# A change to a kernel

A Trainium2 kernel in raw Bass. Each change is traced through the code before it is run; then its result is given, and at the end why.

## The inputs

From the reference program:

~~~python
kernel_name = 'mk_flamingo_gated_d1_seqx_r4_4ac406'
~~~

The reference program's inputs, by name, type and shape:

~~~text
x: float32 [128, 128, 256]
ctx_1024: float32 [128, 128, 256]
fside_Bx16xSxS2_0: float32 [128, 16, 128, 128]
g_xattn: float32 [1]
g_ffn: float32 [1]
L0_xattn_Wq: float32 [256, 256]
L0_xattn_bq: float32 [256]
L0_xattn_Aq: float32 [8, 256]
L0_xattn_Bq: float32 [256, 8]
L0_xattn_Wk: float32 [256, 256]
L0_xattn_bk: float32 [256]
L0_xattn_Ak: float32 [8, 256]
L0_xattn_Bk: float32 [256, 8]
L0_xattn_Wv: float32 [256, 256]
L0_xattn_bv: float32 [256]
L0_xattn_Av: float32 [8, 256]
L0_xattn_Bv: float32 [256, 8]
L0_ffn_Wg: float32 [256, 8]
L0_ffn_bg: float32 [8]
L0_ffn_W1: float32 [8, 256, 256]
L0_ffn_b1: float32 [8, 256]
L0_ffn_W2: float32 [8, 256, 256]
L0_ffn_b2: float32 [8, 256]
~~~

## The kernel

This version passes the check below. Parts that the changes do not touch are left out, as marked.

~~~python
from contextlib import ExitStack
import concourse.bass as bass
from concourse import mybir
F32 = mybir.dt.float32
I32 = mybir.dt.int32
BF16 = mybir.dt.bfloat16
ALU = mybir.AluOpType
ACT = mybir.ActivationFunctionType
AX = mybir.AxisListType
P = 128
N = 128
HID = 256
KC = HID // P
HEADS = 16
D = HID // HEADS
RANK = 8
LORA = 16.0 / RANK
EXPERTS = 8
EPS = 1e-5
TOKENS = N * P
# ... lines 21 to 36 stand in the diff
STRIPS = P // STRIP
C_ID, C_TRI, C_ONE, C_RUN, C_BASE = 0, 128, 256, 384, 416
C_HALF = 448
C_ODD, C_EVEN = 449, 450
C_PART = 451
# ... lines 42 to 52 stand in the diff
    def slot(self, m):
        return self.k % m
    def n(self, mul=1, add=0):
        v = self.k * mul + add
        return self.i * (self.width * mul) + v
    def per(self, m, mul=1, add=0):
        v = (self.k // m) * mul + add
        return self.i * (self.width // m * mul) + v
    def minus(self, lag):
        return At(self.i, self.k - lag, self.width)
    def reached(self, least):
        return not isinstance(self.i, int) or self.i * self.width + self.k >= least
def run_steps(eng, first, last, width, loop_rounds, body, heads=None):
    a, b = loop_rounds
    for s in range(first, a * width):
        body(0, s)
    with eng.bass.Fori(a, b, engines=bass.OrderedEngineSet([eng.engine]), head_slot=heads) as i:
# ... lines 70 to 73 left out
def flamingo_block(nc, x, ctx_in, bias, g_xattn, g_ffn, wqT, bq, aq, bqT, wkT, bk, ak, bkT, wvT, bv, av, bvT,
                   wg, bg, w1, w2, b2, consts, ids_const, out):
    ctx = ExitStack()
    with ctx:
        def sb(name, shape, dt=F32):
            return ctx.enter_context(nc.sbuf_tensor(name, shape, dt))
        def sem(name):
            return ctx.enter_context(nc.semaphore(name))
        rows_dram = nc.dram_tensor("rows_dram", (DUMMY + FT, ROW), F32, kind="Internal").ap()
# ... lines 83 to 89 stand in the diff
        run_on = cst[:, C_RUN:C_RUN + 32]
        add_on = cst[:, C_ACC:C_ACC + 40]
        ebase = cst[:, C_BASE:C_BASE + 32].rearrange("p (j e) -> p j e", e=EXPERTS)
        W = {w: sb(f"w{w}", [P, KC, HID]) for w in "qkv"}
        A = {w: sb(f"a{w}", [RANK, HID]) for w in "qkv"}
        B = {w: sb(f"b{w}", [RANK, HID]) for w in "qkv"}
# ... lines 96 to 98 left out
        bv_all = sb("bv_all", [P, HID])
# ... lines 100 to 102 left out
        tg = sb("tg", [P, 2])
        x_sb = sb("x_sb", [P, 8, HID])
        CT = sb("CT", [P, 4, KC, 2 * P])
# ... lines 106 to 108 left out
        QT = sb("QT", [P, 2, KC, 2 * P])
# ... lines 110 to 112 left out
        OT = sb("OT", [P, HEADS // 4 * P])
        negmax = sb("negmax", [P, 2, HEADS])
        rden = sb("rden", [P, HEADS])
        x2n = sb("x2n", [P, 8, ROW])
        xn2, x2id = x2n[:, :, 0:HID], x2n[:, :, HID]
        ln = x2n[:, :, HID + 1:HID + 9].rearrange("p t (n c) -> p t n c", c=4)
        x2 = sb("x2", [P, 2, HID])
        x2T = sb("x2T", [P, 8, KC, P])
        LT = sb("LT", [P, P])
        wg_pad = sb("wg_pad", [P, KC, CELL])
        st, mv = sb("st", [P, 2, 6]), sb("mv", [P, 2, 2])
        ve = sb("ve", [P, 2])
# ... lines 125 to 131 stand in the diff
        CNT = [z.rearrange("p (e j) -> p j e", j=5) for z in SUMS]
        where = sb("where", [P, 4, EXPERTS])
        slot_f = sb("slot_f", [P, 4])
        slot_i = sb("slot_i", [P, 2, 4], I32)
        j256, j256_later = cst[:, C_ROW:C_ROW + 1], cst[:, C_LATER:C_LATER + 1]
# ... lines 137 to 146 stand in the diff
        tile_eb = sb("tile_eb", [P, 2])
        tail_i = sb("tail_i", [1, EXPERTS], I32)
        tile_tab = sb("tile_tab", [1, 2, P], I32)
        tile_e, tile_b = tile_tab[:, 0, :], tile_tab[:, 1, :]
        ids = sb("ids", [P, 8, HALVES], I32)
        xg = sb("xg", [P, 8, HALVES, ROW])
        w2_sb = CT[:].rearrange("p s c t -> p s (c t)")
        xgT = sb("xgT", [P, 2, KC, FT])
        hT = sb("hT", [P, 2, KC, FT])
        w1_sb = sb("w1_sb", [P, 4, KC * HID + KC])
        b2_all = sb("b2_all", [P, EXPERTS, HID])
        og = sb("og", [P, 2, HALVES, HID])
        x2g = QT[:]
        inv = sb("inv", [P, 8, HALVES])
        bank = [ctx.enter_context(nc.psum_tensor(f"bank{i}", [P, 512], F32)) for i in range(8)]
        b_s, b_t = bank[0:4], bank[4:6]
        b_x, b_o = bank[6], bank[7]
# ... lines 164 to 167 left out
        pos_ps = o_ps[:, 1:HEADS:4, D + 4:D + 4 + EXPERTS]
        cnt_ps = o_ps[:, 2, D + 4:D + 4 + EXPERTS]
        row_ps = [bank[1][0:1, 0:2 * P], b_o[0:1, P:3 * P]]
        def h_bank(t):
            return bank[2] if not t.reached(EARLY_H) else bank[2 + t.slot(2)]
        def y_bank(t):
            return bank[4] if not t.reached(EARLY_Y) else bank[6 + t.slot(2)]
        s_w, s_ab = {w: sem(f"s_w{w}") for w in "qkv"}, {w: sem(f"s_ab{w}") for w in "qkv"}
        s_cst, s_id, s_b, s_g, s_set, s_warm = (sem(t) for t in ("s_cst", "s_id", "s_b", "s_g", "s_set", "s_warm"))
# ... lines 177 to 183 stand in the diff
        st_ok, mv_ok = [sem(f"st_ok{i}") for i in range(2)], [sem(f"mv_ok{i}") for i in range(2)]
        ve_ok, rs_ok, xn_ok, xn2_ok = (sem(t) for t in ("ve_ok", "rs_ok", "xn_ok", "xn2_ok"))
        shift_ok = [sem(f"shift_ok{i}") for i in range(2)]
        xt_ready, xt_evac = sem("xt_ready"), sem("xt_evac")
        v_ready, v_evac = sem("v_ready"), sem("v_evac")
        q_ready, q_evac, k_ready, k_evac = sem("q_ready"), sem("q_evac"), sem("k_ready"), sem("k_evac")
        s_ready, s_used, max_ok, sub_ok = sem("s_ready"), sem("s_used"), sem("max_ok"), sem("sub_ok")
        tr_ready, pt_ready = sem("tr_ready"), sem("pt_ready")
        o_ready, y_ok = sem("o_ready"), sem("y_ok")
        ot_ready, ot_evac = sem("ot_ready"), sem("ot_evac")
        rden_ok, x2_ok = sem("rden_ok"), sem("x2_ok")
        x2_out = [sem(f"x2_out{i}") for i in range(8)]
        x2t_ready, x2t_evac = sem("x2t_ready"), sem("x2t_evac")
        l_ok, lmax_ok, best_ok, run_ok, oh_ok, cnt_ok = (
            sem(t) for t in ("l_ok", "lmax_ok", "best_ok", "run_ok", "oh_ok", "cnt_ok"))
        id_ok, xb_ok = sem("id_ok"), sem("xb_ok")
        lt_ready, lt_evac, s_wg = sem("lt_ready"), sem("lt_evac"), sem("s_wg")
        pos_ok, where_ok, slotf_ok, slot_ok = (sem(t) for t in ("pos_ok", "where_ok", "slotf_ok", "slot_ok"))
        s_tab0, s_tab, eb_ok, eb_ready, tab_ok = (
            sem(t) for t in ("s_tab0", "s_tab", "eb_ok", "eb_ready", "tab_ok"))
        w1_in = [sem(f"w1_in{i}") for i in range(4)]
        w2_in = [sem(f"w2_in{i}") for i in range(4)]
        ids_ok, inv_ok, x2g_ok, x2b_ok = (sem(t) for t in ("ids_ok", "inv_ok", "x2g_ok", "x2b_ok"))
        xg_in = [sem(f"xg_in{i}") for i in range(8)]
        gt_ready, gt_evac, h_ready, h_ok, y_ready, og_ok = (
            sem(t) for t in ("gt_ready", "gt_evac", "h_ready", "h_ok", "y_ready", "og_ok"))
        og_out = [sem(f"og_out{i}") for i in range(2)]
        SETUP_DMAS = 3
        FIRST_DMAS = 2
        WARM = 12
        SETUP_V, SETUP_W = 2, {"q": 4, "k": 5}
        SETUP_BANKS = 4, 5, 3
        x_seq = x.rearrange("(a n) s h -> n s (a h)", a=1)
# ... lines 217 to 223 stand in the diff
        def seq(i, k, lag):
            t = At(i, k - lag, U)
            if isinstance(i, int) and not 0 <= i * U + k - lag < N:
                return None
            return t
        def tile(i, k, lag):
            t = At(i, k - lag, FU)
# ... lines 231 to 236 stand in the diff
        @block.sync
        def _(sp):
            def load(dst, src, done):
                sp.dma_start(dst, src).then_inc(done, 16)
            load(x_sb[:, 0, :], x_seq[0], x_in[0])
            load(cst[:, 0:P], consts[:, 0:P], s_id)
# ... lines 243 to 245 left out
            def step(i, k):
                t = seq(i, k, -6) if k > FIRST else None
                if t and t.slot(2) == 0:
                    if t.reached(8):
                        sp.wait_ge(k_ready, t.per(2, KC, -3 * KC))
                        sp.nop(nofuse=True)
                        sp.wait_ge(v_ready, t.n(1, -6))
                        sp.nop(nofuse=True)
                    sp.dma_start(CT[:, t.k // 2 % 4], ctx_in[t.per(2)]).then_inc(ctx_inn[t.k // 2 % 4], 16)
# ... lines 255 to 269 left out
                if isinstance(i, int) and k == 2:
                    sp.wait_ge(vacant_ok, 3)
                    sp.dma_start(rows_dram[DUMMY:DUMMY + FT, :].rearrange("(p a) r -> p (a r)", p=P),
                                 vacant[:]).then_inc(vacant_out, 16)
                    sp.dma_start(b2_all[:].rearrange("p e h -> p (e h)"), b2.rearrange("(a e) h -> a (e h)", a=1)
                                 .partition_broadcast(P)).then_inc(b2_in, 16)
            step(0, FIRST + 1)
            load(cst[:, P:C_END], consts[:, P:C_END], s_cst)
# ... lines 278 to 286 left out
            for n, q in enumerate(x2_out):
                sp.wait_ge(q, 16 * len(range(n, EARLY_COUNT - 4, 8)))
            sp.wait_ge(k_ready, N // 2 * KC)
            sp.wait_ge(v_ready, N)
            sp.wait_ge(tab_ok, 1)
            def fstep(i, k):
                if k == TAIL_BY and not isinstance(i, int):
                    sp.wait_ge(tail_out, i * 16 + 16)
                    sp.nop(nofuse=True)
                t = tile(i, k, -2)
                if t:
                    if t.reached(4):
                        sp.wait_ge(y_ready, t.n(1, -3))
                        sp.nop(nofuse=True)
                    e = sp.value_load(tile_e[0:1, bass.ds(t.n(), 1)], min_val=0, max_val=EXPERTS - 1)
                    sp.dma_start(w1_sb[:, t.slot(4)], w1[e]).then_inc(w1_in[t.slot(4)], 16)
                    sp.dma_start(w2_sb[:, t.slot(4)], w2[e]).then_inc(w2_in[t.slot(4)], 16)
                if isinstance(i, int) and k == EARLY - 3:
                    for q in x2_out:
                        sp.wait_ge(q, 16 * (N // 8))
                    sp.wait_ge(vacant_out, 16)
                    sp.wait_ge(tab_ok, 2)
                t = tile(i, k, -3)
                if t:
                    if t.reached(8):
# ... lines 312 to 319 stand in the diff
                    sp.dma_start(rows_dram[bass.ds(first, FT), :].rearrange("(p a) r -> p (a r)", p=P),
# ... lines 321 to 327 stand in the diff
            nc.gpsimd.memset(x2n[:, :, HID:ROW], 0.0).then_inc(s_setg, 1)
            pool.wait_ge(s_setg, 2)
            def subtract_max(t, h):
                pool.wait_ge(max_ok, t.n(2, h + 1))
                s = sc[:, t.slot(4), 1024 * h:1024 * h + 1024].rearrange("p (h k) -> p h k", h=8)
                m = negmax[:, t.slot(2), 8 * h:8 * h + 8].unsqueeze(2).broadcast_to([P, 8, P])
                nc.gpsimd.tensor_tensor(s, s, m, ALU.add).then_inc(sub_ok, 1)
            def step(i, k):
# ... lines 336 to 340 left out
                if norms:
# ... lines 342 to 344 left out
                    if done and done.reached(8):
                        pool.wait_ge(x2_out[row], done.per(8, 16))
# ... lines 347 to 351 left out
                    nc.gpsimd.tensor_scalar(ve[:, a:b], mv[:, a:b, 1], EPS, None, ALU.add).then_inc(ve_ok, 1)
# ... lines 353 to 357 left out
                    for n in range(a, b):
                        nc.gpsimd.tensor_scalar(ln[:, row, n, 1:2], ln[:, row, n, 0:1], mv[:, n, 0:1], -1.0,
                                                ALU.mult, ALU.mult).then_inc(shift_ok[n], 1)
# ... lines 361 to 369 left out
                if t:
                    pool.wait_ge(slot_ok, t.per(4, 1, 1))
                    pool.wait_ge(id_ok, t.per(4, 1, 1))
                    pool.wait_ge(xn2_ok, t.n(1, 1))
                    pool.nop(nofuse=True)
                    g, j = t.k // 4 % 2, t.slot(4)
                    nc.gpsimd.indirect_dma_start(
                        rows_dram, bass.IndirectOffsetOnAxis(ap=slot_i[:, g, j:j + 1], axis=0),
# ... lines 378 to 381 left out
            def fstep(i, k):
                t = tile(i, k, 2)
                if t:
# ... lines 385 to 391 stand in the diff
                        ).then_inc(og_out[t.slot(2)], 16)
            fstep(0, 2)
            fstep(0, 3)
            for k in range(N + 5, LAST + 1):
                step(0, k)
            run_steps(pool, 4, FLAST, FU, FLOOP, fstep)
        @block.tensor
        def _(pe):
            mm = nc.tensor.matmul
            pe.wait_ge(s_warm, 1)
            for n in range(WARM):
                mm(bank[7][:, 0:P], xgT[:, 0, 0, 0:P], xgT[:, 0, 0, 0:P], start=True, stop=True)
            for n, w in enumerate("vqk"):
                pe.wait_ge(s_ab[w], 16 * 2)
                for c in range(KC):
                    ins = mm(bank[SETUP_BANKS[n]][:, c * HID:(c + 1) * HID], A[w][:, c * P:(c + 1) * P], B[w][:],
                             start=True, stop=True)
                ins.then_inc(s_setp, 1)
            pe.wait_ge(s_id, 16)
            def scores(t):
                pair, sq = t.k // 2 % 2, t.slot(2)
                if sq == 0:
                    pe.wait_ge(q_evac, t.per(2, 1, 1))
                    pe.wait_ge(k_evac, t.per(2, 1, 1))
                if t.reached(1):
                    pe.wait_ge(s_used, t.n(4))
                for c in range(KC):
                    for j in range(STRIPS):
                        rows = slice(STRIP * j, STRIP * j + STRIP)
                        ins = mm(b_s[j][:, 2 * P * c:2 * P * c + 2 * P], QT[rows, pair, c, P * sq:P * sq + P],
                                 KT[rows, pair, c, sq].rearrange("p e k -> p (e k)"), start=True, stop=True,
                                 tile_position=(STRIP * j, 0))
                        if c == KC - 1:
                            ins.then_inc(s_ready, 1)
            def turn(t, q, lt=None):
# ... lines 427 to 432 left out
                for h in range(4):
                    o = 512 * q + P * h
                    ins = nc.tensor.transpose(b_t[q % 2][:, P * h:P * h + P], sc[:, t.slot(4), o:o + P], ident)
                ins.then_inc(tr_ready, 1)
            def tile_rows(later):
                pe.wait_ge(s_used, 4 * N)
                pe.wait_ge(eb_ok, later + 1)
                for n in range(2):
                    ins = nc.tensor.transpose(row_ps[later][:, P * n:P * n + P], tile_eb[:, n:n + 1], ident)
                ins.then_inc(eb_ready, 1)
            def project(w, t, moving, ready):
                if not t.reached(1):
                    pe.wait_ge(s_setd, SETUP_W[w])
                for o in range(KC):
                    for c in range(KC):
                        ins = mm(b_s[o][:, 0:2 * P], W[w][:, c, o * P:o * P + P], moving[:, c, :],
                                 start=(c == 0), stop=(c == KC - 1))
                    ins.then_inc(ready, 1)
            def step(i, k):
# ... lines 452 to 459 left out
                if gate and gate.slot(4) == 3:
# ... lines 461 to 465 left out
                    for c in range(KC):
                        for j in range(4):
                            ins = mm(b_lt[CELL * j:CELL * j + CELL, :], wg_pad[:, c, :],
                                     x2T[:, (gate.k - 3 + j) % 8, c, :], start=(c == 0), stop=(c == KC - 1),
                                     tile_position=(0, CELL * j))
                    ins.then_inc(lt_ready, 1)
                if fin:
                    pe.wait_ge(pt_ready, fin.n(4, 4))
                    pe.wait_ge(xt_evac, nxt.n() if nxt else N)
                    for h in range(HEADS):
                        j = h % 4
                        ins = mm(b_x[CELL * j:CELL * j + CELL, P * (h // 4):P * (h // 4) + P],
                                 V[:, fin.slot(8), h, :], PT[:, fin.slot(2), P * h:P * h + P],
                                 start=True, stop=True, tile_position=(0, CELL * j))
                    ins.then_inc(ot_ready, 1)
                if prev:
                    turn(prev, 0)
                    turn(prev, 1, gate if gate and gate.slot(4) == 3 else None)
                if isinstance(i, int) and k == N:
                    tile_rows(0)
                ins = None
                if old:
                    pe.wait_ge(x2_ok, old.n(1, 1))
                elif was_gate:
                    pe.wait_ge(l_ok, was_gate.per(4, 1, 1) if was_gate.slot(4) == 3 else was_gate.per(4))
                if fin:
                    pe.wait_ge(ot_evac, fin.n(1, 1))
                    for g in range(HEADS // 4):
                        ins = nc.tensor.transpose(b_o[:, P * g:P * g + P], OT[:, P * g:P * g + P], ident)
                if gate and gate.slot(4) == 3:
                    pe.wait_ge(lt_evac, gate.per(4, 1, 1))
# ... lines 497 to 509 stand in the diff
                    pe.nop(nofuse=True).then_inc(o_ready, 1)
                if cur and (qry or ky):
                    pe.wait_ge(s_used, cur.n(4, 2))
                if qry and qry.slot(2) == 0:
                    if qry.reached(2):
                        pe.wait_ge(k_evac, qry.per(2))
                    pe.wait_ge(xt_evac, qry.n(1, 2))
                    project("q", qry, XT[:, qry.k // 2 % 2], q_ready)
                if ky and ky.slot(2) == 0:
                    pe.wait_ge(q_evac, ky.per(2, 1, 1))
                    pe.wait_ge(ctx_inn[ky.k // 2 % 4], ky.per(8, 16, 16))
# ... lines 521 to 523 left out
                if val:
                    pair, tok = val.k // 2 % 4, P * val.slot(2)
                    pe.wait_ge(ctx_inn[pair], val.per(8, 16, 16))
# ... lines 527 to 530 left out
                    for c in range(KC):
                        ins = mm(b_v[:, 0:HID], CT[:, pair, c, tok:tok + P], W["v"][:, c, :],
                                 start=(c == 0), stop=(c == KC - 1))
                    ins.then_inc(v_ready, 1)
                if old:
# ... lines 536 to 541 left out
                    for c in range(KC):
                        ins = nc.tensor.transpose(b_x2[:, c * P:c * P + P],
                                                  xn2[:, old.slot(8), c * P:c * P + P], ident)
                    ins.then_inc(x2t_ready, 1)
                if nxt:
# ... lines 547 to 551 left out
                    for c in range(KC):
                        ins = nc.tensor.transpose(b_x[:, c * P:c * P + P],
                                                  xn[:, nxt.slot(2), c * P:c * P + P], ident)
                    ins.then_inc(xt_ready, 1)
                if prev:
                    turn(prev, 2)
                    turn(prev, 3)
            run_steps(pe, FIRST, N + 1, U, LOOP, step, {pe.engine: 0})
            def fstep(i, k):
                t = tile(i, k, -1)
                if t:
                    pe.wait_ge(xg_in[t.slot(8)], t.per(8, 16, 16))
# ... lines 564 to 570 stand in the diff
                    ins.then_inc(gt_ready, 1)
                t = tile(i, k, 0)
                if t:
                    pe.wait_ge(gt_evac, t.n(1, 1))
                    pe.wait_ge(w1_in[t.slot(4)], t.per(4, 16, 16))
                    if t.reached(EARLY_H):
                        pe.wait_ge(h_ok, t.n(1, -1))
                    elif t.reached(1):
# ... lines 579 to 587 stand in the diff
                    pe.wait_ge(h_ok, t.n(1, 1))
                    pe.wait_ge(w2_in[t.slot(4)], t.per(4, 16, 16))
                    if t.reached(EARLY_Y):
# ... lines 591 to 597 stand in the diff
                                     w2_sb[:, t.slot(4), c * HID:c * HID + HID], start=(c == 0), stop=(c == KC - 1))
                    ins.then_inc(y_ready, 1)
            fstep(0, -1)
# ... lines 601 to 616 left out
        def _(act):
# ... lines 618 to 622 left out
            nc.scalar.activation(tg[:], g_raw[:], ACT.Tanh).then_inc(s_seta, 1)
            def queries(t):
# ... lines 625 to 627 left out
                if not t.reached(1):
                    act.wait_ge(s_setb, 3)
                for o in range(KC):
                    act.wait_ge(q_ready, t.per(2, KC, o + 1))
                    ins = nc.scalar.activation(QT[:, pair, o, :], b_s[o][:, 0:2 * P],
                                               ACT.Identity, bias=bq_col[:, o:o + 1])
                ins.then_inc(q_evac, 1)
            def keys(t):
# ... lines 636 to 638 left out
                for o in range(KC):
                    act.wait_ge(k_ready, t.per(2, KC, o + 1))
                    for e in range(2):
                        ins = nc.scalar.activation(
# ... lines 643 to 657 left out
            def step(i, k):
# ... lines 659 to 664 left out
                if fin:
# ... lines 666 to 668 left out
                    nc.scalar.copy(OT[:], b_x[:]).then_inc(ot_evac, 1)
# ... lines 670 to 680 left out
                if val:
# ... lines 682 to 684 left out
                    nc.scalar.copy(V[:, val.slot(8), :, 0:D],
                                   b_v[:, 0:HID].rearrange("p (h d) -> p h d", d=D)).then_inc(v_evac, 1)
                if old:
                    act.wait_ge(x2t_ready, old.n(1, 1))
                    if old.reached(8):
                        act.wait_ge(lt_ready, old.per(4, 1, -1))
                    nc.scalar.copy(x2T[:, old.slot(8)], b_x2[:, 0:HID].rearrange("p (c t) -> p c t", t=P)
                                   ).then_inc(x2t_evac, 1)
                if nxt:
                    pair, tok = nxt.k // 2 % 2, P * nxt.slot(2)
                    act.wait_ge(xt_ready, nxt.n(1, 1))
                    if nxt.reached(4):
                        act.wait_ge(q_ready, nxt.per(2, KC, -KC))
                    nc.scalar.copy(XT[:, pair, :, tok:tok + P],
                                   b_x[:, 0:HID].rearrange("p (c t) -> p c t", t=P)).then_inc(xt_evac, 1)
# ... lines 700 to 703 left out
            def fstep(i, k):
                t = tile(i, k, -1)
                if t:
# ... lines 707 to 713 stand in the diff
                    act.wait_ge(h_ready, t.n(1, 1))
# ... lines 715 to 722 stand in the diff
            step(0, N + 2)
            fstep(0, 0)
            fstep(0, 1)
# ... lines 726 to 728 left out
            run_steps(act, 2, FLAST, FU, FLOOP, fstep)
        @block.vector
        def _(dve):
            def clear():
                for n in range(4):
                    nc.vector.memset(V[:, 2 * n:2 * n + 2, :, D:CELL], 1.0).then_inc(s_ones, 1)
            def scale_biases():
                dve.wait_ge(s_b, 16 * 3)
                dve.wait_ge(s_cst, 16)
                dve.wait_ge(s_seta, 1)
                nc.vector.tensor_scalar(bv_all[:], bv_all[:], tg[:, 0:1], None, ALU.mult).then_inc(s_bv, 1)
                nc.vector.tensor_scalar(bq_col[:], bq_col[:], D ** -0.5, None, ALU.mult).then_inc(s_setb, 1)
                for e in range(2):
                    nc.vector.tensor_scalar(bk_half[:, e, :], bk_col[:], half_rows[e], None, ALU.mult).then_inc(s_setb, 1)
            def merge_weights():
                dve.wait_ge(s_seta, 1)
                for n, w in enumerate("vqk"):
                    dve.wait_ge(s_setp, n + 1)
                    dve.wait_ge(s_w[w], 16)
                    nc.vector.scalar_tensor_tensor(out=W[w][:], in0=bank[SETUP_BANKS[n]][:].rearrange("p (c h) -> p c h", c=KC),
                                                   scalar=LORA, in1=W[w][:], op0=ALU.mult, op1=ALU.add).then_inc(s_setd, 1)
                    if w == "v":
                        dve.wait_ge(s_setd, 1)
                        dve.wait_ge(s_ones, 4)
                        nc.vector.tensor_scalar(W["v"][:], W["v"][:], tg[:, 0:1], None, ALU.mult).then_inc(s_setd, 1)
                    if w == "q":
                        dve.wait_ge(s_setd, 3)
# ... lines 756 to 761 stand in the diff
                nc.vector.memset(terms0[:], 0.0).then_inc(s_tab0, 1)
                nc.vector.memset(upto[:], 0.0).then_inc(s_tab0, 1)
                nc.vector.memset(taken[:], 0.0).then_inc(s_tab0, 1)
                nc.vector.memset(size[:], 0.0).then_inc(s_setr, 1)
                nc.vector.memset(vacant[:], 0.0).then_inc(vacant_ok, 1)
                dve.wait_ge(vacant_ok, 1)
                nc.vector.memset(vacant[:].rearrange("p (a r) -> p a r", a=HALVES)[:, :, HID], float(NO_TOKEN)
                                 ).then_inc(vacant_ok, 1)
                nc.vector.memset(vacant[:].rearrange("p (a r) -> p a r", a=HALVES)[:, :, HID + 5], 1.0
                                 ).then_inc(vacant_ok, 1)
                dve.wait_ge(s_set, 16 * SETUP_DMAS)
                dve.wait_ge(s_setr, 3)
                dve.wait_ge(s_setg, 2)
                nc.vector.tensor_copy(x2id, ids8[:]).then_inc(s_setr, 1)
                dve.wait_ge(s_wg, 1)
                nc.vector.tensor_copy(wg_pad[:, :, 0:EXPERTS], wg_sb[:]).then_inc(s_wg, 1)
            def add_bias(t, q):
                if q == 0:
                    dve.wait_ge(bias_in[t.slot(4)], t.per(4, 32, 32))
                dve.wait_ge(s_ready, t.n(4, q + 1))
                s = sc[:, t.slot(4), 512 * q:512 * q + 512]
                nc.vector.tensor_tensor(s, b_s[q][:], s, ALU.add).then_inc(s_used, 1)
# ... lines 784 to 791 left out
            def stats(t, n):
                if t and n == 0:
                    if t.reached(1):
                        dve.wait_ge(mv_ok[0], t.n())
                    dve.wait_ge(x_in[t.slot(8)], t.per(8, 16, 16))
# ... lines 797 to 836 left out
            def step(i, k):
# ... lines 838 to 858 left out
                if here.reached(2) and (gate or done or grp):
# ... lines 860 to 865 left out
                    if grp and grp.slot(4) == 3:
                        nc.vector.tensor_tensor(where[:], pos_ps, ebase, ALU.add).then_inc(pos_ok, 1)
                        if isinstance(i, int) and k == EARLY_COUNT:
                            nc.vector.tensor_copy(cnt0[:], cnt_ps).then_inc(s_tab0, 1)
                        if isinstance(i, int) and k == LAST_COUNT:
                            nc.vector.tensor_copy(cnt[:], cnt_ps).then_inc(s_tab, 1)
                    if done:
                        nc.vector.reciprocal(rden[:], o_ps[:, :, D]).then_inc(rden_ok, 1)
# ... lines 874 to 876 left out
                        nc.vector.tensor_tensor(y, y, rden[:].unsqueeze(2).broadcast_to([P, HEADS, D]),
                                                ALU.mult).then_inc(y_ok, 1)
# ... lines 879 to 883 left out
                        nc.vector.tensor_tensor(x2[:, done.slot(2), :].rearrange("p (h d) -> p h d", d=D), y,
                                                x_sb[:, done.slot(8), :].rearrange("p (h d) -> p h d", d=D),
                                                ALU.add).then_inc(x2_ok, 1)
# ... lines 887 to 891 left out
            def first_tiles():
                dve.wait_ge(s_tab0, 4)
                nc.vector.tensor_copy(terms0[:, 1, EXPERTS:EXPERTS + 1], j256).then_inc(s_tab0, 1)
                nc.vector.tensor_scalar(rest0[:], cnt0[:], (FT - 1) / 2, TO_FT, ALU.subtract, ALU.add).then_inc(s_tab0, 1)
                dve.wait_ge(s_tab0, 6)
                nc.vector.tensor_scalar(full0[:], rest0[:], TO_FT, None, ALU.subtract).then_inc(s_tab0, 1)
                dve.wait_ge(s_tab0, 7)
                nc.vector.tensor_tensor_scan(end0[:], full0[:], zero16[:, 0:EXPERTS], 0.0, ALU.add, ALU.add
                                             ).then_inc(s_tab0, 1)
                nc.vector.tensor_tensor(jump0[:], cst[:, C_JUMP:C_JUMP + EXPERTS], full0[:], ALU.subtract).then_inc(s_tab0, 1)
                dve.wait_ge(s_tab0, 8)
                nc.vector.tensor_scalar(terms0[:, 0, 0:EXPERTS], end0[:], j256, None, ALU.is_le).then_inc(s_tab0, 1)
                nc.vector.tensor_scalar(upto[:, 1:1 + EXPERTS], end0[:], float(EARLY * FT), None, ALU.min).then_inc(s_tab0, 1)
                dve.wait_ge(s_tab0, 10)
# ... lines 906 to 912 stand in the diff
            nc.vector.memset(xgT[:], 0.0).then_inc(s_warm, 1)
            step(0, FIRST)
            step(0, FIRST + 1)
# ... lines 916 to 921 left out
            set_up_routing()
            run_steps(dve, 0, N, U, LOOP, step, {dve.engine: 0})
            dve.wait_ge(b2_in, 16)
# ... lines 925 to 993 stand in the diff
                fstep(0, k)
            step(0, N + 2)
            step(0, N + 3)
# ... lines 997 to 1004 left out
            nc.vector.tensor_scalar(tile_tab[:, :, EARLY:P],
                                    row_ps[1].rearrange("p (n j) -> p n j", n=2)[:, :, EARLY:P],
                                    float(DUMMY), None, ALU.min).then_inc(tab_ok, 1)
            dve.wait_ge(tab_ok, 2)
            run_steps(dve, 5, FLAST, FU, FLOOP, fstep)
def kernel(**inputs):
# ... lines 1011 to 1034 left out
    w1 = np.stack([chunks(m).reshape(P, KC * HID) for m in a["L0_ffn_W1"]])
    b1 = a["L0_ffn_b1"].reshape(EXPERTS, KC, P).transpose(0, 2, 1)
    arrays["w1"] = np.ascontiguousarray(np.concatenate([w1, b1], axis=2))
    arrays["w2"] = np.stack([chunks(m).reshape(P, KC * HID) for m in a["L0_ffn_W2"]])
    arrays["b2"] = a["L0_ffn_b2"]
    c = np.zeros((P, C_END), np.float32)
    c[:, C_ID:C_ID + P] = np.eye(P)
    c[:, C_TRI:C_TRI + P] = np.triu(np.ones((P, P)), 1)
    c[:, C_ONE:C_ONE + P] = 1
    c[:, C_HALF] = -0.5
    c[:, C_ODD] = np.arange(P) // D % 2
    c[:, C_EVEN] = 1 - c[:, C_ODD]
    c[0:3, C_PART:C_PART + 3] = np.eye(3)
    c[:, C_RUN:C_RUN + 32] = np.tile(np.arange(EXPERTS) > 0, 4)
    c[:, C_ACC:C_ACC + 40] = np.tile(np.arange(5) > 0, EXPERTS)
    c[:, C_BASE:C_BASE + 32] = np.tile(np.arange(EXPERTS) * STRIDE, 4)
    for j in range(4):
# ... lines 1052 to 1062 stand in the diff
    order = ["x", "ctx_in", "bias", "g_xattn", "g_ffn", "wqT", "bq", "aq", "bqT", "wkT", "bk", "ak", "bkT",
             "wvT", "bv", "av", "bvT", "wg", "bg", "w1", "w2", "b2", "consts", "ids_const"]
    aps = [nc.dram_tensor(f"in_{n}", arrays[n].shape, mybir.dt.from_np(arrays[n].dtype), kind="ExternalInput").ap()
           for n in order]
    out = nc.dram_tensor("out_0", (N, P, HID), F32, kind="ExternalOutput").ap()
# ... lines 1068 to 1070 left out
~~~

## The check

Each version is built for the chip and then run in the instruction-level simulator with its race detector on. The run must end, and the outputs must be finite and agree with the reference within bounds. A version can fail by a data race, a semaphore race, a deadlock, NaN or inf, wrong values, a read of memory that it has not written, or a refusal by the build. The simulator fills memory that was never written with NaN and refuses most reads of bytes that still belong to an earlier tile.

## Change 1, to the kernel above

~~~diff
--- before.py
+++ after.py
@@ -21,16 +21,18 @@
 U = 8
 FT = 256
 HALVES = FT // P
-TILES = 71
+TILES = 72
 FU = 8
-EARLY = 8
-EARLY_H, EARLY_Y = EARLY - 1, EARLY - 2
+WHOLE = TILES // FU * (FU - 1)
+EARLY = 7
+EARLY_H, EARLY_Y = 7, 6
 EARLY_COUNT, LAST_COUNT = N - 8, N + 4
 NO_TOKEN = 1 << 20
 STRIDE = TOKENS + FT
 DUMMY = EXPERTS * STRIDE
 ROW = 272
-KINDS = 2 * EXPERTS
+KINDS = 2 * EXPERTS + 1
+OFF = 1 << 20
 TO_FT = float(3 << 30)
 CELL = 32
 STRIP = 32
@@ -42,11 +44,11 @@
 C_TAKE = 454
 C_EB = 486
 C_JUMP = 494
-C_NEXT = 510
-C_ROW = 526
-C_ACC = 527
-C_LATER = 567
-C_END = 568
+C_NEXT = 511
+C_ROW = 528
+C_ACC = 529
+C_LATER = 569
+C_END = 570
 class At:
     def __init__(self, i, k, width):
         self.i, self.k, self.width = i, k, width
@@ -83,7 +85,8 @@
         cst = sb("cst", [P, C_END])
         ids8 = sb("ids8", [P, 8])
         vacant = sb("vacant", [P, 2 * ROW])
-        ident, tri, ones = cst[:, C_ID:C_ID + P], cst[:, C_TRI:C_TRI + P], cst[:, C_ONE:C_ONE + P]
+        ident = cst[:, C_ID:C_ID + P]
+        tri, ones = sb("tri", [P, P], BF16), sb("ones", [P, P], BF16)
         minus_half = sb("minus_half", [P, 1])
         take = cst[:, C_TAKE:C_TAKE + 32]
         half_rows = [cst[:, C_EVEN:C_EVEN + 1], cst[:, C_ODD:C_ODD + 1]]
@@ -125,7 +128,7 @@
         L = sb("L", [P, 4, EXPERTS])
         lmax, best = sb("lmax", [P, 4]), sb("best", [P, 4, EXPERTS])
         run = sb("run", [P, 4 * EXPERTS])
-        tally = sb("tally", [P, 2, 44])
+        tally = sb("tally", [P, 2, 44], BF16)
         SEEN = [tally[:, 1 - g, 4:44] for g in range(2)]
         SUMS = [tally[:, g, 0:40] for g in range(2)]
         OH = [z.rearrange("p (e j) -> p j e", j=5)[:, 1:5, :] for z in SEEN]
@@ -137,10 +140,11 @@
         cnt0, rest0, full0 = sb("cnt0", [P, EXPERTS]), sb("rest0", [P, EXPERTS]), sb("full0", [P, EXPERTS])
         end0, jump0 = sb("end0", [P, EXPERTS]), sb("jump0", [P, EXPERTS])
         terms0, upto = sb("terms0", [P, 2, 1 + EXPERTS]), sb("upto", [P, 1 + EXPERTS])
-        taken, left = sb("taken", [P, KINDS]), sb("left", [P, KINDS])
+        taken, left = sb("taken", [P, EXPERTS]), sb("left", [P, EXPERTS])
+        rear = sb("rear", [P, 1 + EXPERTS])
         cnt, rest = sb("cnt", [P, EXPERTS]), sb("rest", [P, EXPERTS])
         size = sb("size", [P, 1 + KINDS])
-        zero16, end = sb("zero16", [P, KINDS]), sb("end", [P, KINDS])
+        zero16, end = sb("zero16", [P, 2 * EXPERTS]), sb("end", [P, KINDS])
         jump, step_up = sb("jump", [P, KINDS]), sb("step_up", [P, EXPERTS])
         past = sb("past", [P, KINDS])
         terms = sb("terms", [P, 2, 1 + KINDS])
@@ -177,7 +181,7 @@
         s_bv, b2_in, b2_ok = sem("s_bv"), sem("b2_in"), sem("b2_ok")
         vacant_ok, vacant_out, tail_out = sem("vacant_ok"), sem("vacant_out"), sem("tail_out")
         s_setp, s_setd, s_seta, s_setg = sem("s_setp"), sem("s_setd"), sem("s_seta"), sem("s_setg")
-        s_setb, s_setr, s_ones = sem("s_setb"), sem("s_setr"), sem("s_ones")
+        s_setb, s_setr, s_ones, s_tri = (sem(t) for t in ("s_setb", "s_setr", "s_ones", "s_tri"))
         x_in = [sem(f"x_in{i}") for i in range(8)]
         ctx_inn = [sem(f"ctx_in{i}") for i in range(4)]
         bias_in = [sem(f"bias_in{i}") for i in range(4)]
@@ -217,7 +221,7 @@
         out_rows = out.rearrange("n s h -> (n s) h")
         LOOP = (2, N // U - 1)
         FIRST, LAST = -6, N + 8
-        FLOOP = (1, TILES // FU)
+        FLOOP = (1, TILES // FU - 1)
         FFIRST, FLAST = -3, TILES + 1
         TAIL_AT, TAIL_BY = 0, 5
         block = ctx.enter_context(nc.Block())
@@ -231,6 +235,12 @@
             if isinstance(i, int) and not 0 <= i * FU + k - lag < TILES:
                 return None
             return t
+        def halves(t):
+            return 1 if t.slot(FU) == FU - 1 else HALVES
+        def sent(t):
+            rounds, k = divmod(t.k, FU)
+            per_round = (FU - t.slot(2)) * 16
+            return t.i * per_round + rounds * per_round + k // 2 * (16 * HALVES)
         def norms_at(i, k):
             which = [n for n, lag in enumerate((-5, 2)) if seq(i, k, lag)]
             return (which[0], which[-1] + 1) if which else None
@@ -312,8 +322,9 @@
                         sp.wait_ge(og_ok, t.n(1, -7))
                         sp.nop(nofuse=True)
                     b = sp.value_load(tile_b[0:1, bass.ds(t.n(), 1)], min_val=0, max_val=DUMMY)
-                    sp.dma_start(xg[:, t.slot(8)].rearrange("p a r -> p (a r)"),
-                                 rows_dram[bass.ds(b, FT), :].rearrange("(p a) r -> p (a r)", p=P)
+                    m = halves(t)
+                    sp.dma_start(xg[:, t.slot(8), 0:m].rearrange("p a r -> p (a r)"),
+                                 rows_dram[bass.ds(b, P * m), :].rearrange("(p a) r -> p (a r)", p=P)
                                  ).then_inc(xg_in[t.slot(8)], 16)
                 if k == (EARLY - 2 if isinstance(i, int) else TAIL_AT) and (not isinstance(i, int) or i == 0):
                     first = sp.value_load(tail_i[0:1, bass.ds(i, 1)], min_val=0, max_val=DUMMY - FT)
@@ -321,7 +332,7 @@
                                  vacant[:]).then_inc(tail_out, 16)
             run_steps(sp, FFIRST, FLAST, FU, FLOOP, fstep)
             for n, q in enumerate(og_out):
-                sp.wait_ge(q, 16 * HALVES * len(range(n, TILES, 2)))
+                sp.wait_ge(q, 16 * (FU - n) * (TILES // FU))
         @block.gpsimd
         def _(pool):
             nc.gpsimd.memset(minus_half[:], -0.5).then_inc(s_setg, 1)
@@ -385,7 +396,7 @@
                     pool.wait_ge(ids_ok, t.n(1, 1))
                     pool.wait_ge(og_ok, t.n(1, 1))
                     pool.nop(nofuse=True)
-                    for a in range(HALVES):
+                    for a in range(halves(t)):
                         nc.gpsimd.indirect_dma_start(
                             out_rows, bass.IndirectOffsetOnAxis(ap=ids[:, t.slot(8), a:a + 1], axis=0),
                             og[:, t.slot(2), a, :], None, bounds_check=TOKENS - 1, oob_is_err=False
@@ -497,13 +508,13 @@
                     ins = mm(log_ps, LT[:], take, start=True, stop=True)
                 if grp and grp.slot(4) == 3:
                     if not grp.reached(4):
-                        pe.wait_ge(s_cst, 16)
+                        pe.wait_ge(s_tri, 2)
                     g = grp.k // 4 % 2
                     pe.wait_ge(cnt_ok, grp.per(4, 1, 1))
-                    mm(pos_ps, tri, OH[g], start=True, stop=False)
-                    ins = mm(pos_ps, ones, CNT[g][:, 0:4, :], start=False, stop=True)
+                    mm(pos_ps, tri[:], OH[g], start=True, stop=False)
+                    ins = mm(pos_ps, ones[:], CNT[g][:, 0:4, :], start=False, stop=True)
                     if isinstance(i, int) and k in (EARLY_COUNT, LAST_COUNT):
-                        ins = mm(cnt_ps, ones, CNT[g][:, 4, :], start=True, stop=True)
+                        ins = mm(cnt_ps, ones[:], CNT[g][:, 4, :], start=True, stop=True)
                 if ins:
                     ins.then_inc(o_ready, 1)
                 elif gate or grp:
@@ -564,7 +575,7 @@
                     if t.reached(2):
                         pe.wait_ge(gt_evac, t.n(1, -1))
                     for c in range(KC):
-                        for a in range(HALVES):
+                        for a in range(halves(t)):
                             o = c * FT + a * P
                             ins = nc.tensor.transpose(bank[t.slot(2)][:, o:o + P],
                                                       xg[:, t.slot(8), a, c * P:c * P + P], ident)
@@ -579,9 +590,9 @@
                         pe.wait_ge(h_ok, t.n())
                     for o in range(KC):
                         for c in range(KC):
-                            ins = mm(h_bank(t)[:, FT * o:FT * o + FT],
+                            ins = mm(h_bank(t)[:, FT * o:FT * o + P * halves(t)],
                                      w1_sb[:, t.slot(4), c * HID + o * P:c * HID + o * P + P],
-                                     xgT[:, t.slot(2), c, :], start=(c == 0), stop=(c == KC - 1))
+                                     xgT[:, t.slot(2), c, 0:P * halves(t)], start=(c == 0), stop=(c == KC - 1))
                     ins.then_inc(h_ready, 1)
                 t = tile(i, k, 1)
                 if t:
@@ -591,7 +602,7 @@
                         pe.wait_ge(og_ok, t.n(1, -1))
                     elif t.reached(1):
                         pe.wait_ge(og_ok, t.n())
-                    for a in range(HALVES):
+                    for a in range(halves(t)):
                         y_half = y_bank(t)[:, HID * a:HID * a + HID]
                         for c in range(KC):
                             ins = mm(y_half, hT[:, t.slot(2), c, a * P:a * P + P],
@@ -707,7 +718,9 @@
                     act.wait_ge(gt_ready, t.n(1, 1))
                     if t.reached(2):
                         act.wait_ge(h_ready, t.n(1, -1))
-                    nc.scalar.copy(xgT[:, t.slot(2)], bank[t.slot(2)][:].rearrange("p (c t) -> p c t", t=FT)
+                    rows = P * halves(t)
+                    nc.scalar.copy(xgT[:, t.slot(2), :, 0:rows],
+                                   bank[t.slot(2)][:].rearrange("p (c t) -> p c t", t=FT)[:, :, 0:rows]
                                    ).then_inc(gt_evac, 1)
                 t = tile(i, k, 0)
                 if t:
@@ -715,8 +728,8 @@
                     if t.reached(2):
                         act.wait_ge(y_ready, t.n(1, -1))
                     for o in range(KC):
-                        ins = nc.scalar.activation(hT[:, t.slot(2), o, :],
-                                                   h_bank(t)[:, FT * o:FT * o + FT], ACT.Gelu,
+                        ins = nc.scalar.activation(hT[:, t.slot(2), o, 0:P * halves(t)],
+                                                   h_bank(t)[:, FT * o:FT * o + P * halves(t)], ACT.Gelu,
                                                    bias=w1_sb[:, t.slot(4), KC * HID + o:KC * HID + o + 1])
                     ins.then_inc(h_ok, 1)
             fstep(0, -1)
@@ -756,6 +769,8 @@
                         nc.vector.tensor_scalar(W["q"][:], W["q"][:], D ** -0.5, None, ALU.mult).then_inc(s_setd, 1)
             def set_up_routing():
                 nc.vector.memset(tally[:], 0.0).then_inc(s_setr, 1)
+                nc.vector.tensor_copy(tri[:], cst[:, C_TRI:C_TRI + P]).then_inc(s_tri, 1)
+                nc.vector.tensor_copy(ones[:], cst[:, C_ONE:C_ONE + P]).then_inc(s_tri, 1)
                 nc.vector.memset(wg_pad[:], 0.0).then_inc(s_wg, 1)
                 nc.vector.memset(zero16[:], 0.0).then_inc(s_setr, 1)
                 nc.vector.memset(terms[:], 0.0).then_inc(s_tab, 1)
@@ -906,7 +921,7 @@
                 nc.vector.tensor_tensor(terms0[:, 1, 0:EXPERTS], terms0[:, 0, 0:EXPERTS], jump0[:], ALU.mult
                                         ).then_inc(s_tab0, 1)
                 dve.wait_ge(s_tab0, 11)
-                nc.vector.tensor_tensor(taken[:, 0:EXPERTS], upto[:, 1:1 + EXPERTS], upto[:, 0:EXPERTS], ALU.subtract
+                nc.vector.tensor_tensor(taken[:], upto[:, 1:1 + EXPERTS], upto[:, 0:EXPERTS], ALU.subtract
                                         ).then_inc(s_tab0, 1)
                 dve.wait_ge(s_tab0, 12)
                 nc.vector.tensor_reduce(tile_eb[:], terms0[:], AX.X, ALU.add).then_inc(eb_ok, 1)
@@ -925,69 +940,84 @@
             nc.vector.tensor_scalar(b2_all[:], b2_all[:], tg[:, 1:2], None, ALU.mult).then_inc(b2_ok, 1)
             step(0, N + 1)
             def later_tiles():
-                full, part = size[:, 1:1 + EXPERTS], size[:, 1 + EXPERTS:1 + KINDS]
+                full, pad, part = size[:, 1:1 + EXPERTS], size[:, 1 + EXPERTS:2 + EXPERTS], size[:, 2 + EXPERTS:1 + KINDS]
                 dve.wait_ge(s_tab0, 13)
                 dve.wait_ge(s_tab, 2)
                 nc.vector.tensor_tensor(terms[:, 1, KINDS:KINDS + 1], j256_later, taken[:, 0:1], ALU.add).then_inc(s_tab, 1)
-                nc.vector.tensor_scalar(rest[:], cnt[:], (FT - 1) / 2, TO_FT, ALU.subtract, ALU.add).then_inc(s_tab, 1)
+                nc.vector.tensor_scalar(rest[:], cnt[:], 0.5, TO_FT, ALU.subtract, ALU.add).then_inc(s_tab, 1)
                 nc.vector.tensor_tensor(tail_i[:], cnt[0:1, :], cst[0:1, C_EB:C_EB + EXPERTS], ALU.add).then_inc(s_tab, 1)
                 dve.wait_ge(s_tab, 4)
                 nc.vector.tensor_scalar(full, rest[:], TO_FT, None, ALU.subtract).then_inc(s_tab, 1)
                 dve.wait_ge(s_tab, 6)
+                nc.vector.tensor_tensor(left[:], full, taken[:], ALU.subtract).then_inc(s_tab, 1)
                 nc.vector.tensor_tensor(part, cnt[:], full, ALU.is_gt).then_inc(s_tab, 1)
                 dve.wait_ge(s_tab, 7)
-                nc.vector.tensor_scalar(part, part, float(FT), None, ALU.mult).then_inc(s_tab, 1)
+                nc.vector.tensor_tensor_scan(end[:, 0:EXPERTS], left[:], zero16[:, 0:EXPERTS], 0.0, ALU.add, ALU.add
+                                             ).then_inc(s_tab, 1)
                 dve.wait_ge(s_tab, 8)
-                nc.vector.tensor_tensor(left[:], size[:, 1:1 + KINDS], taken[:], ALU.subtract).then_inc(s_tab, 1)
+                nc.vector.tensor_scalar(part, part, float(P), None, ALU.mult).then_inc(s_tab, 1)
+                dve.wait_ge(s_tab, 9)
+                nc.vector.tensor_scalar(rear[:, 0:1], end[:, EXPERTS - 1:EXPERTS], float((WHOLE - EARLY) * FT), None, ALU.max
+                                        ).then_inc(s_tab, 1)
                 nc.vector.tensor_tensor(step_up[:], full, size[:, 0:EXPERTS], ALU.subtract).then_inc(s_tab, 1)
+                dve.wait_ge(s_tab, 10)
+                nc.vector.tensor_copy(rear[:, 1:1 + EXPERTS], part).then_inc(s_tab, 1)
+                dve.wait_ge(s_tab, 11)
+                nc.vector.tensor_tensor(pad, rear[:, 0:1], end[:, EXPERTS - 1:EXPERTS], ALU.subtract).then_inc(s_tab, 1)
+                dve.wait_ge(s_tab, 13)
+                nc.vector.tensor_tensor_scan(end[:, EXPERTS:KINDS], rear[:], zero16[:, 0:1 + EXPERTS], 0.0, ALU.add, ALU.add
+                                             ).then_inc(s_tab, 1)
+                dve.wait_ge(s_tab, 14)
                 nc.vector.tensor_tensor(jump[:], cst[:, C_JUMP:C_JUMP + KINDS], size[:, 1:1 + KINDS], ALU.subtract
                                         ).then_inc(s_tab, 1)
-                dve.wait_ge(s_tab, 9)
-                nc.vector.tensor_tensor_scan(end[:], left[:], zero16[:], 0.0, ALU.add, ALU.add).then_inc(s_tab, 1)
-                dve.wait_ge(s_tab, 11)
+                dve.wait_ge(s_tab, 15)
+                nc.vector.tensor_scalar(past[:], end[:], j256_later, None, ALU.is_le).then_inc(s_tab, 1)
+                dve.wait_ge(s_tab, 16)
                 nc.vector.tensor_tensor(jump[:, 0:EXPERTS - 1], jump[:, 0:EXPERTS - 1], taken[:, 1:EXPERTS], ALU.add
                                         ).then_inc(s_tab, 1)
-                nc.vector.tensor_tensor(jump[:, EXPERTS - 1:KINDS - 1], jump[:, EXPERTS - 1:KINDS - 1], step_up[:], ALU.add
+                nc.vector.tensor_tensor(jump[:, EXPERTS:KINDS - 1], jump[:, EXPERTS:KINDS - 1], step_up[:], ALU.add
                                         ).then_inc(s_tab, 1)
-                dve.wait_ge(s_tab, 12)
-                nc.vector.tensor_scalar(past[:], end[:], j256_later, None, ALU.is_le).then_inc(s_tab, 1)
-                dve.wait_ge(s_tab, 15)
+                dve.wait_ge(s_tab, 17)
                 nc.vector.tensor_tensor(terms[:, 0, 0:KINDS], past[:], cst[:, C_NEXT:C_NEXT + KINDS], ALU.mult
                                         ).then_inc(s_tab, 1)
+                dve.wait_ge(s_tab, 19)
                 nc.vector.tensor_tensor(terms[:, 1, 0:KINDS], past[:], jump[:], ALU.mult).then_inc(s_tab, 1)
-                dve.wait_ge(s_tab, 17)
+                dve.wait_ge(s_tab, 21)
                 nc.vector.tensor_reduce(tile_eb[:], terms[:], AX.X, ALU.add).then_inc(eb_ok, 1)
             def fstep(i, k):
                 t = tile(i, k, 2)
                 if t:
                     dve.wait_ge(y_ready, t.n(1, 1))
                     if t.reached(2):
-                        dve.wait_ge(og_out[t.slot(2)], t.per(2, 16 * HALVES))
+                        dve.wait_ge(og_out[t.slot(2)], sent(t))
                     dve.wait_ge(x2b_ok, t.n(1, 1))
-                    nc.vector.scalar_tensor_tensor(out=og[:, t.slot(2)].rearrange("p a h -> p (a h)"),
-                                                   in0=y_bank(t)[:], scalar=tg[:, 1:2],
-                                                   in1=x2g[:, t.slot(2)].rearrange("p a h -> p (a h)"),
+                    m = halves(t)
+                    nc.vector.scalar_tensor_tensor(out=og[:, t.slot(2), 0:m].rearrange("p a h -> p (a h)"),
+                                                   in0=y_bank(t)[:, 0:HID * m], scalar=tg[:, 1:2],
+                                                   in1=x2g[:, t.slot(2), 0:m].rearrange("p a h -> p (a h)"),
                                                    op0=ALU.mult, op1=ALU.add).then_inc(og_ok, 1)
                 t = tile(i, k, -1)
                 if t:
                     dve.wait_ge(xg_in[t.slot(8)], t.per(8, 16, 16))
-                    nc.vector.tensor_copy(ids[:, t.slot(8), :], xg[:, t.slot(8), :, HID]).then_inc(ids_ok, 1)
-                    nc.vector.reciprocal(inv[:, t.slot(8), :], xg[:, t.slot(8), :, HID + 5]).then_inc(inv_ok, 1)
+                    m = halves(t)
+                    nc.vector.tensor_copy(ids[:, t.slot(8), 0:m], xg[:, t.slot(8), 0:m, HID]).then_inc(ids_ok, 1)
+                    nc.vector.reciprocal(inv[:, t.slot(8), 0:m], xg[:, t.slot(8), 0:m, HID + 5]).then_inc(inv_ok, 1)
                 t = tile(i, k, 1)
                 if t:
                     dve.wait_ge(inv_ok, t.n(1, 1))
                     if t.reached(2):
                         dve.wait_ge(og_ok, t.n(1, -1))
-                    for a in range(HALVES):
+                    m = halves(t)
+                    for a in range(m):
                         nc.vector.tensor_scalar(x2g[:, t.slot(2), a, :], xg[:, t.slot(8), a, 0:HID],
                                                 xg[:, t.slot(8), a, HID + 6:HID + 7], inv[:, t.slot(8), a:a + 1],
-                                                ALU.subtract, ALU.mult).then_inc(x2g_ok, 1)
+                                                ALU.subtract, ALU.mult).then_inc(x2g_ok, HALVES // m)
                     if not t.reached(1):
                         dve.wait_ge(b2_ok, 1)
                     e = dve.value_load(tile_e[0:1, bass.ds(t.n(), 1)], min_val=0, max_val=EXPERTS - 1)
                     dve.wait_ge(x2g_ok, t.n(HALVES, HALVES))
-                    nc.vector.tensor_tensor(x2g[:, t.slot(2)], x2g[:, t.slot(2)],
-                                            b2_all[:, bass.ds(e, 1), :].broadcast_to([P, HALVES, HID]), ALU.add
+                    nc.vector.tensor_tensor(x2g[:, t.slot(2), 0:m], x2g[:, t.slot(2), 0:m],
+                                            b2_all[:, bass.ds(e, 1), :].broadcast_to([P, m, HID]), ALU.add
                                             ).then_inc(x2b_ok, 1)
             dve.wait_ge(tab_ok, 1)
             for k in range(-1, 2):
@@ -1052,11 +1082,14 @@
         c[CELL * j:CELL * j + EXPERTS, C_TAKE + EXPERTS * j:C_TAKE + EXPERTS * j + EXPERTS] = np.eye(EXPERTS)
     c[:, C_EB:C_EB + EXPERTS] = np.arange(EXPERTS) * STRIDE
     c[:, C_JUMP:C_JUMP + KINDS] = STRIDE
-    c[:, C_JUMP + EXPERTS - 1] = -(EXPERTS - 1) * STRIDE
+    c[:, C_JUMP + EXPERTS - 1] = OFF
+    c[:, C_JUMP + EXPERTS] = -(EXPERTS - 1) * STRIDE - OFF
     c[:, C_NEXT:C_NEXT + KINDS] = 1
-    c[:, [C_NEXT + EXPERTS - 1, C_NEXT + KINDS - 1]] = 1 - EXPERTS
+    c[:, C_NEXT + EXPERTS - 1] = 0
+    c[:, [C_NEXT + EXPERTS, C_NEXT + KINDS - 1]] = 1 - EXPERTS
     c[:, C_ROW] = np.arange(P) * FT
-    c[:, C_LATER] = (np.arange(P) - EARLY) * FT
+    turn, place = np.divmod(np.arange(P), FU)
+    c[:, C_LATER] = np.where(place < FU - 1, (turn * (FU - 1) + place) * FT, WHOLE * FT + turn * P) - EARLY * FT
     arrays["consts"] = c
     arrays["ids_const"] = (np.arange(P)[:, None] + P * np.arange(8)[None, :] - 8 * P).astype(np.float32)
     nc = bacc.Bacc("TRN2", target_bir_lowering=False, num_devices=1)
~~~

### Trace

1. The hunks in order.
   - Constants: TILES 72, WHOLE 63, EARLY 7, KINDS 17, OFF; EARLY_H and EARLY_Y stay 7 and 6. C_ offsets move.
   - `tri`, `ones` become BF16 tensors; `tally` becomes BF16.
   - `taken`, `left` shrink; `rear`, `s_tri` are new; `zero16` keeps 16.
   - FLOOP; `halves`, `sent`.
   - SP: shorter xg load, moved tail trigger, final og_out waits.
   - Pool: scatters per half. PE: s_tri wait, bf16 matmuls, half widths. ACT: half widths.
   - DVE: tri/ones copies, `later_tiles` rewritten, fstep by halves, x2g_ok steps.
   - Host constants.

2. Column offsets. C_JUMP 494+17=511, C_NEXT 511+17=528, C_ROW 528, C_ACC 529+40=569, C_LATER 569, C_END 570. No overlap.

3. Does bf16 lose counts? OH holds 0/1. A tally entry counts at most 128 sequences for one partition, exact in bf16. Both operands of each matmul are bf16 and PSUM holds fp32. The line that writes SUMS is left out.
   The copies to `tri` and `ones` increment s_tri twice, and PE waits `s_tri, 2` before the first use. The DVE wait on s_cst is in `scale_biases`; its call stands among left-out lines.

4. og_out arithmetic. Per round, slot 0 takes tiles 0,2,4,6: 4×32=128=(8-0)×16. Slot 1 takes 1,3,5,7: 3×32+16=112=(8-1)×16. `sent` for place 7 gives 96, the sum of tiles 1,3,5. A loop trip with k-2=-2 gives divmod (-1,6), so (i-1)×128+96, right. Final waits are 1152 and 1008, equal to nine rounds.

5. x2g_ok: a half tile makes one operation that increments by 2, a whole tile two by 1; `t.n(HALVES, HALVES)` is met either way. The Trainium skill's overview speaks of compute semaphores stepping by 1; a step of 2 on one ordered engine meets no second waiter here. og, x2g, hT, xgT and the banks are all cut to the same `halves(t)`. Place 7 is always half, so xg slot 7's second half is never read.

6. `later_tiles` semaphore walk. On entry s_tab is 2. Then terms 3, rest 4, tail_i 5, full 6, left 7, part 8, scan 9, scaled part 10, rear[0] 11, step_up 12, rear copy 13, pad 14, second scan 15, jump 16, past 17, two jump adds 18 and 19, terms 20 and 21. Each wait (4,6,7,8,9,10,11,13,14,15,16,17,19,21) covers its producer on the strictly FIFO engine. No stale read.

7. Table arithmetic. After crossing experts 0..7, the base is OFF above, so padding clips to DUMMY. Crossing the pad subtracts OFF and 7×STRIDE and adds full[0]: expert 0, offset full[0]. Later parts add STRIDE-part+step_up. The expert number goes 7, 7, 0, ..., 7. Capacity is 63×256+9×128=17280, the greatest multiple of 128 under 16384+8×127=17400. Values are right.

8. Which rows do the tiles now read past an expert's count? `rest = cnt - 0.5 + TO_FT` rounds to the nearest 256, so a whole tile can reach up to 127 rows past cnt, and a half tile likewise. Those rows hold data only once SP writes `vacant` at `tail_i` = cnt + expert base.

9. When is expert 0's tail written and when is it read? SP prologue:
   - k=4 waits tab_ok 2, then `t = tile(i, k, -3)` is tile 7, and its load of 128 rows is issued.
   - `if k == (EARLY - 2 if isinstance(i, int) else TAIL_AT)` fires at k=5, after that step's load of tile 8.
   Tile 7 has C_LATER = 63×256-7×256 = 14336, the start of the half tiles: when the whole tiles fit in 63, it is the first expert with a part. If that is expert 0, rows from cnt to full+128 are read before their tail write is issued, and the write follows with no wait on xg_in.

10. Does some wait order the pair? At k=5 SP waits `y_ready, t.n(1,-3)`, 4 for tile 7, and og_ok 1 for tile 8. Neither implies tile 7's load landed. The wait on tail_out stands only at `k == TAIL_BY and not isinstance(i, int)`, first at i=1, k=5. The Trainium skill's DMA page states that DMAs through the same engine are not ordered, only the completion semaphore orders them. So the read and the write of the same DRAM rows are open together.

11. Does it hold for other counts? If expert 0 rounds up instead, its last whole tile crosses cnt. Tile 8 is read at k=5 just before the write; tiles 9 to 15 are read after the write but at or before i=1, k=4, ahead of the first tail_out wait. Tile 15, half slot 1, is read at i=1, k=4, while expert 1's tail is issued at i=1, k=0 and awaited only at k=5. When slot 0 falls to a later expert, rows not yet written are read. Before the change the partial tiles came last, from tile 56, loaded after waits for the tails; that cover is gone.

12. Other deadlock risk: SP stops for tab_ok 2 after tiles 0..6. DVE resumes at fstep 5, so it needs tile 5 at most before. PE's order is left out.

13. Weighing: the arithmetic holds, but the half tiles and rounded-up tiles read tail rows in flight or before the write. Forecast: the unordered DMA accesses to rows_dram are reported as a data race on expert 0's tail; the next most likely first sign is NaN from unwritten rows.

Verdict before the run: it fails with a data race (chance of passing: 17 in 100).

### Result

The version produced NaN or inf.

~~~text
NonfiniteError: rows_dram has 27200 nan elements, 78.125%
~~~

## Trying a fix

Step 9 found it. The 27200 elements are 100 rows of ROW = 272; at 78.125% the read covers 128 rows, a half tile with 28 written rows. The repair must land every expert's `vacant` tail before tile 7, because a half may belong to any expert.

~~~diff
--- before.py
+++ after.py
@@ -301,7 +301,4 @@
             sp.wait_ge(tab_ok, 1)
             def fstep(i, k):
-                if k == TAIL_BY and not isinstance(i, int):
-                    sp.wait_ge(tail_out, i * 16 + 16)
-                    sp.nop(nofuse=True)
                 t = tile(i, k, -2)
                 if t:
@@ -317,4 +314,10 @@
                     sp.wait_ge(vacant_out, 16)
                     sp.wait_ge(tab_ok, 2)
+                    for e in range(EXPERTS):
+                        first = sp.value_load(tail_i[0:1, bass.ds(e, 1)], min_val=0, max_val=DUMMY - FT)
+                        sp.dma_start(rows_dram[bass.ds(first, FT), :].rearrange("(p a) r -> p (a r)", p=P),
+                                     vacant[:]).then_inc(tail_out, 16)
+                    sp.wait_ge(tail_out, 16 * EXPERTS)
+                    sp.nop(nofuse=True)
                 t = tile(i, k, -3)
                 if t:
@@ -327,8 +330,4 @@
                                  rows_dram[bass.ds(b, P * m), :].rearrange("(p a) r -> p (a r)", p=P)
                                  ).then_inc(xg_in[t.slot(8)], 16)
-                if k == (EARLY - 2 if isinstance(i, int) else TAIL_AT) and (not isinstance(i, int) or i == 0):
-                    first = sp.value_load(tail_i[0:1, bass.ds(i, 1)], min_val=0, max_val=DUMMY - FT)
-                    sp.dma_start(rows_dram[bass.ds(first, FT), :].rearrange("(p a) r -> p (a r)", p=P),
-                                 vacant[:]).then_inc(tail_out, 16)
             run_steps(sp, FFIRST, FLAST, FU, FLOOP, fstep)
             for n, q in enumerate(og_out):
~~~

All eight tails start after `tab_ok` 2 and the `x2_out` waits, and the single full count 128 on `tail_out` precedes tile 7's load. The tails start at `cnt`, beyond the rows of tiles 0 to 6, and stay inside each expert's STRIDE. The wait needs only DMAs, so it adds no cycle. After that wait the loop's partial waits are redundant, and they are dropped. What remains is a second fault in the half-tile path, or register pressure from eight more loads; both look less likely than a pass. Chance of passing: 82 in 100.

The patched version passed the check.

The run confirms that landing all eight tails before tile 7's load cures the fault; it was not on a chip. It does not show whose half tile was read, nor does it test alone the removal of the loop's waits. The change's half tiles and new tile order stay. The patch gives up the overlap of the tail writes with the loads from tile 7 on, since SP stops at `k` = 4 until they land. `TAIL_AT` and `TAIL_BY` no longer serve any printed line.

## Why change 1 failed

A padding write must have landed before the first load of an incomplete block. `C_LATER` places such a block in tile 7, and `vacant_out` covers just the `DUMMY` rows. Before change 1, partial tiles followed all whole ones, at tile 57 or later, behind the tail writes and `tail_out` waits. A chip would be harmed too (not run): the scatter index comes from column `HID`, and unwritten rows need not hold `NO_TOKEN`.

The trace in hindsight. Steps 9 and 11 reached the cause, but step 13 ranked it second: "the unordered DMA accesses to rows_dram are reported as a data race". The read-write pair in step 10 is complete only once the tail write is issued. The read of missing rows comes before that, because SP issues tile 7's load one `fstep` before any tail write.

Step 9 treated the case "If that is expert 0", and step 11 added that of a later expert. Both are one fault: no tail at all is written before `k` = 5, so an incomplete block in tile 7 fails whichever expert owns it.

Step 11's "from tile 56" is off by one. The partial counts sum to a multiple of 256 below 8 × 256, so at most 1792 rows. That leaves at least 57 whole tiles, indices 0 to 56.

Step 10 rests on too wide a rule: within one ring a later packet's write does come after an earlier packet's read. Nothing orders the load and the tail write across engines, over which their packets may be spread. The overlap of step 10 was not reported. The patched version does not have it, since all tails land before the load.

To carry over. When a change moves partial tiles earlier in a schedule, compare the step that loads the first one with the step that issues its padding write. If the load comes first in program order, forecast a read of unwritten memory ahead of a race on the same rows. If the write comes first, look for a wait on its full completion count before the load.
